# A change to a kernel

A Trainium2 kernel in raw Bass for eight cores. Each change is traced through the code before it is run; then its result is given, and at the end why.

## The inputs

From the reference program:

~~~python
kernel_name = 'mk_flamingo_gated_d2_seqx_r8_7586e9'
~~~

The reference program's inputs, by name, type and shape, before any split over the cores:

~~~text
x: float32 [64, 64, 256]
ctx_512: float32 [64, 64, 64]
g_xattn: float32 [2]
g_ffn: float32 [2]
L0_ffn_gate_w: float32 [1024, 256]
L0_ffn_gate_b: float32 [1024]
L0_ffn_val_w: float32 [1024, 256]
L0_ffn_val_b: float32 [1024]
L0_ffn_out_w: float32 [256, 1024]
L0_ffn_out_b: float32 [256]
L1_xattn_Wq: float32 [2048, 256]
L1_xattn_w_kc_q: float32 [16, 128, 192]
L1_xattn_w_kc_kv: float32 [16, 128, 64]
L1_xattn_W_qr: float32 [16, 192, 64]
L1_xattn_W_kr: float32 [16, 64, 64]
L1_xattn_Wo: float32 [256, 2048]
L1_ffn_gate_w: float32 [8, 256]
L1_ffn_gate_b: float32 [8]
L1_ffn_bias: float32 [8]
L1_ffn_w1: float32 [8, 176, 256]
L1_ffn_b1: float32 [8, 176]
L1_ffn_w2: float32 [8, 256, 176]
L1_ffn_b2: float32 [8, 256]
~~~

## The kernel

This version passes the check below. Parts that the changes do not touch are left out, as marked.

~~~python
from contextlib import ExitStack
import numpy as np
import concourse.bass as bass
from concourse import mybir
ALU = mybir.AluOpType
ACT = mybir.ActivationFunctionType
AX = mybir.AxisListType
F32 = mybir.dt.float32
F16 = mybir.dt.float16
BF16 = mybir.dt.bfloat16
U16 = mybir.dt.uint16
CORES = 8
P = 128
ALL_BATCH, SEQ, D = 64, 64, 256
BATCH = ALL_BATCH // CORES
TILES = BATCH * SEQ // P
CD = 64
EPS = 1e-5
HID = 1024
# ... lines 20 to 22 left out
PAIRS1 = HEADS1 // 2
GROUP = 4
GROUPS = HEADS1 // GROUP
EXPERTS, EH = 8, 176
EB = EXPERTS * EH // P
ROUND0 = 1536.0
MAGIC = float(2 ** 23 + 0x6600)
BIG = float(1.5 * 2 ** 23)
S_Q = 2.0 ** 6
S_K = 2.0 ** 4
S_L = 2.0 ** 6
S_P = 8.0
S_R = 2.0 ** 20
GATES = 32
WARM = 12
# ... lines 38 to 44 stand in the diff
    return {name: slice(int(a), int(b)) for name, a, b in zip(sizes, at[:-1], at[1:])}, int(at[-1])
def in_order(*stages):
    items = [(number, n, i, len(numbers)) for n, (work, numbers) in enumerate(stages) for i, number in enumerate(numbers)]
    for number, n, i, count in sorted(items):
        if count == 1:
            stages[n][0]()
        else:
            stages[n][0](i, i % 2)
def build(nc, d, out):
    with ExitStack() as ctx:
        def sb(name, shape, dt=F32):
            return ctx.enter_context(nc.sbuf_tensor(name, shape, dt))
        def sem(name):
            return ctx.enter_context(nc.semaphore(name))
        xs = sb("xs", [P, TILES, D])
# ... lines 60 to 62 left out
        khT = sb("khT", [P, BATCH, SEQ], F16)
        klT = sb("klT", [P, BATCH, SEQ], F16)
        early_at, n_early = offsets(EARLY)
        tables_at, n_tables = offsets(TABLES)
        late_at, n_late = offsets(LATE)
        halves_at, n_halves = offsets(HALVES)
        early = sb("early", [P, n_early])
        tables = sb("tables", [P, n_tables])
        late = sb("late", [P, n_late])
        halves = sb("halves", [P, n_halves], U16)
        graw, idf, rowhalf = (early[:, early_at[n]] for n in ("g", "ident", "rowhalf"))
        kvmask = early[:, early_at["kvmask"]].bitcast(F16)
        lomask = early[:, early_at["lomask"]].rearrange("p (b k) -> p b k", b=2)
        cosT, sinT, cosN, sinN = (tables[:, tables_at[n]] for n in ("cosT", "sinT", "cosN", "sinN"))
        before = late[:, late_at["before"]].rearrange("p (a b) -> p a b", a=8)
        rowsel, gb, gbias, b1c, bo = (late[:, late_at[n]] for n in ("rowsel", "gb", "gbias", "b1", "bo"))
        gwT = late[:, late_at["gwT"]].rearrange("p (c e) -> p c e", c=2)
        b2f = late[0:3 * GATES, late_at["b2"]]
        bgvf = late[0:16, late_at["bgv"]]
# ... lines 82 to 89 stand in the diff
        half = sb("half", [P, 1])
        ones_sum = sb("ones_sum", [P, P])
        gam = sb("gam", [P, 4])
        rgam = sb("rgam", [P, 4])
        wabs = sb("wabs", [P, 3])
        wgv = sb("wgv", [P, 2, 2 * HID], BF16)
        wow = sb("wow", [P, 8, D], BF16)
        bgv = sb("bgv", [6, 2 * HID], BF16)
        rcol = sb("rcol", [16, 2])
        bpart = sb("bpart", [16, 3, P], BF16)
        wA = sb("wA", [P, 2, HEADS1 * CD])
        wB = sb("wB", [P, PAIRS1, D])
        warm = wA[:, 0, 0:256].bitcast(F16)
        w1T = sb("w1T", [P, 2, EXPERTS * EH])
        w2T = sb("w2T", [P, EB, D])
        gb8 = sb("gb8", [P, EXPERTS])
        b2s = sb("b2s", [3 * GATES, 3, D], BF16)
# ... lines 107 to 113 stand in the diff
            def __init__(self, at):
                self.at = at
            def take(self, shape, dt=F32, rows=P):
                n = int(np.prod(shape))
                words = n if dt == F32 else (n + 1) // 2
                a = arena[0:rows, self.at:self.at + words]
                self.at += words + words % 2
                assert self.at <= ARENA
                if dt != F32:
                    a = a.bitcast(dt)
                names = "abcdef"[:len(shape)]
                if len(shape) > 1:
                    a = a.rearrange(f"p ({' '.join(names)}) -> p {' '.join(names)}", **dict(zip(names, shape)))
                return a
        class Norm:
            bn, agg, var, rstd, shift, xn = (sem(f"ln_{n}") for n in ("bn", "agg", "var", "rstd", "shift", "xn"))
            def __init__(self, layer, mem, scale):
                self.base = layer * TILES
# ... lines 132 to 134 left out
                self.out = mem.take([2, D])
        def stats(v, ln, x_ready, left=()):
# ... lines 137 to 152 left out
            def variance(t, p):
                v.wait_ge(ln.agg, ln.base + t + 1)
                v.tensor_scalar(ln.ve[:, p, :], ln.mv[:, p, 1:2], EPS, ln.scale ** -2, ALU.add, ALU.mult).then_inc(ln.var, 1)
            return sums, moments, variance
        def rstd(g, ln):
            def f(t, p):
# ... lines 159 to 163 left out
                g.tensor_scalar(ln.sh[:, p, :], ln.mv[:, p, 0:1], ln.rs[:, p, :], -1.0, ALU.mult, ALU.mult).then_inc(ln.shift, 1)
# ... lines 165 to 176 left out
        ld_early, ld_tables, ld_late, ld_halves, ld_x0, ld_x, ld_ctx, ld_kT, ld_kTs, ld_w0, ld_w1, ld_w2, ld_bias = (sem(f"ld_{n}") for n in (
            "early", "tables", "late", "halves", "x0", "x", "ctx", "kT", "kTs", "w0", "w1", "w2", "bias"))
        warm_done, init_done, tanh_done, gate_done, g_done = sem("warm_done"), sem("init_done"), sem("tanh_done"), sem("gate_done"), sem("g_done")
        k_hi, k_lo, b2_done, b2_joined = (sem(n) for n in ("k_hi", "k_lo", "b2_done", "b2_joined"))
        q_abs, q_sum, q_gam, q_rg, q_r1, q_r2, q_bf, q_bias = (
            sem(f"q_{n}") for n in ("abs", "sum", "gam", "rg", "r1", "r2", "bf", "bias"))
        m_ld = [sem("m_ld0"), sem("m_ld1")]
        m_ez = sem("m_ez")
        m_u, m_ue, m_v, m_ve, m_a, m_ah, m_b, m_bh = (
            sem(f"m_{n}") for n in ("u", "ue", "v", "ve", "a", "ah", "b", "bh"))
        m1 = Arena(0)
        ln1 = Norm(0, m1, S_Q)
        qA = m1.take([2, 2, 4, SEQ], F16)
        qB = m1.take([2, 2, 4, SEQ], F16)
        kA = m1.take([2, 2, 8, SEQ], F16)
        kB = m1.take([2, 2, 8, SEQ], F16)
# ... lines 193 to 198 left out
        (a_qt, a_qe, a_qb, a_ql, a_kx, a_ky, a_kb, a_p1, a_mx, a_mt, a_nm, a_s, a_exp, a_vx, a_pv, a_oe, a_o, a_rec, a_att,
         a_x, a_vz) = (sem(f"a_{n}") for n in (
             "qt", "qe", "qb", "ql", "kx", "ky", "kb", "p1", "mx", "mt", "nm", "s", "exp", "vx", "pv", "oe", "o", "rec", "att",
             "x", "vz"))
        m0 = Arena(m1.at)
        dq_in = m0.take([2, GROUP, 2, RR], rows=QC)
        et_in = m0.take([2, GROUP // 2, 2, CD])
        cq_in = m0.take([2, GROUP, 2, KD], rows=QC)
        wq_in = m0.take([2, GROUP, D])
        ckv_in = m0.take([2, GROUP, CD])
        wo_in = m0.take([2, GROUP, D])
        usb = m0.take([GROUP // 2, KD])
        vsb = m0.take([GROUP, CD])
        m3 = Arena(0)
        ln3 = Norm(2, m3, 1.0)
        xT3 = m3.take([2, 2, P])
        qa = m3.take([2, 2, PAIRS1, P], F16)
# ... lines 216 to 233 stand in the diff
        m2.at = ffn_at
        sil = m2.take([2, HID])
        val = m2.take([2, HID])
        hm = m2.take([2, HID])
        ln2 = Norm(1, m2, 1.0)
        gx = m2.take([2, 4])
        sg = m2.take([2, 2])
        xm = m2.take([2, D])
# ... lines 242 to 244 left out
        rqT = m2.take([2, P], BF16, rows=6)
        gh = m2.take([2, 4])
        hqT = m2.take([2, 8, P], BF16)
        xb = m2.take([2, D])
        (f_ab, f_c1, f_c2, f_c3, f_sc, f_xm, f_rq, f_tr, f_xe, f_gp, f_vp, f_sil, f_h, f_ha, f_h1, f_h2,
         f_hm, f_ht, f_he, f_o, f_xb, f_x) = (sem(f"f_{n}") for n in (
             "ab", "c1", "c2", "c3", "sc", "xm", "rq", "tr", "xe", "gp", "vp", "sil", "h", "ha", "h1",
             "h2", "hm", "ht", "he", "o", "xb", "x"))
        m5 = Arena(m2.at)
# ... lines 254 to 269 left out
        cT16 = m4.take([2, P], BF16, rows=3 * GATES)
        hf = m4.take([2, EB * P])
        sh4 = m4.take([2, EB * P])
        (e_tr, e_te, e_hf, e_sc, e_s1, e_rt, e_md, e_th, e_rk, e_cc, e_ct, e_cte, e_h, e_sl, e_cb2, e_y, e_x,
         e_out) = (sem(f"e_{n}") for n in (
# ... lines 275 to 277 left out
        CHUNKS4 = [(0, 4), (4, 8), (8, EB)]
# ... lines 279 to 286 left out
        def keys_high(engine, t):
            return engine.tensor_tensor(kA[:, t % 2], khT[:, bass.ts(t, 2), :].unsqueeze(2).broadcast_to([P, 2, 8, SEQ]),
                                        kvmask.unsqueeze(1).unsqueeze(3).broadcast_to([P, 2, 8, SEQ]), ALU.mult)
        block = ctx.enter_context(nc.Block())
        @block.sync
        def _(sp):
# ... lines 293 to 312 left out
            sp.dma_start(late[:, :], d["late"]).then_inc(ld_late, 16)
            sp.dma_start(halves[:, :], d["halves"]).then_inc(ld_halves, 16)
# ... lines 315 to 317 left out
            for row, part in enumerate((0, 1, 2, 0, 1, 0)):
                sp.dma_start(bgv[row:row + 1, :].rearrange("o (r n) -> o r n", r=16), bpart[:, part, :]).then_inc(ld_bias, 16)
# ... lines 320 to 322 left out
            for t in range(TILES):
                sp.wait_ge(e_x, t + 1)
                sp.dma_start(out[bass.ts(t, P), :], xs[:, t, :]).then_inc(e_out, 16)
            sp.wait_ge(e_out, 16 * TILES)
        @block.gpsimd
        def _(g):
# ... lines 329 to 339 left out
            def bias_scale():
                g.wait_ge(ld_late, 16)
                g.wait_ge(q_rg, 1)
                for k in range(2):
                    g.tensor_scalar(rcol[:, k:k + 1], rowsel[0:16, k:k + 1], rgam[0:16, k:k + 1], None, ALU.mult).then_inc(q_bias, 1)
                g.wait_ge(q_bias, 2)
                g.tensor_tensor(rcol[:, 0:1], rcol[:, 0:1], rcol[:, 1:2], ALU.add).then_inc(q_bias, 1)
                g.wait_ge(q_bias, 3)
                g.tensor_scalar(bgvf, bgvf, rcol[:, 0:1], None, ALU.mult).then_inc(q_bias, 1)
            def bias_parts(n, p):
                g.wait_ge(q_bias, 4 + 2 * n)
                g.tensor_copy(bpart[:, n, :], bgvf).then_inc(q_bias, 1)
                if n < 2:
                    g.wait_ge(q_bias, 5 + 2 * n)
                    g.tensor_tensor(bgvf, bgvf, bpart[:, n, :], ALU.subtract).then_inc(q_bias, 1)
# ... lines 355 to 360 left out
            def a_keys(t, p):
# ... lines 362 to 367 left out
                g.tensor_tensor(kB[:, p], src.unsqueeze(2).broadcast_to([P, 2, 8, SEQ]),
                                lomask.unsqueeze(3).broadcast_to([P, 2, 8, SEQ]), ALU.mult).then_inc(a_kb, 1)
            def a_values(t, p):
# ... lines 371 to 375 left out
                g.tensor_tensor(vx[:, p].rearrange("t n (k i) -> t n k i", k=2)[:, :, :, 0:8],
                                ctx2[:, bass.ts(t, 2), :].rearrange("t b (n k i) -> t (b n) k i", n=4, k=2),
                                rowhalf.unsqueeze(1).unsqueeze(3).broadcast_to([P, 8, 2, 8]),
                                ALU.mult).then_inc(a_vx, 1)
            def f_rparts(t, p):
# ... lines 381 to 386 left out
                g.tensor_tensor(rres[:, p, 0:1], r, rpart[:, p, 0:1], ALU.subtract).then_inc(f_rq, 1)
# ... lines 388 to 390 left out
                g.tensor_tensor(rres[:, p, 1:2], rres[:, p, 0:1], rpart[:, p, 3:4], ALU.subtract).then_inc(f_rq, 1)
                g.wait_ge(f_rq, 5 * t + 4)
                g.tensor_copy(rpart[:, p, 5:6], rres[:, p, 1:2]).then_inc(f_rq, 1)
            def f_round(t, p):
# ... lines 395 to 399 left out
                g.tensor_scalar(hm[:, p], val[:, p], gh[:, p, 2:3], MAGIC, ALU.mult, ALU.add).then_inc(f_hm, 1)
            def f_xbias(t, p):
                if t == 0:
                    g.wait_ge(gate_done, 2)
                g.wait_ge(a_x, t + 1)
                if t >= 2:
                    g.wait_ge(f_x, t - 1)
                g.tensor_tensor(xb[:, p], xs[:, t, :], bo, ALU.add).then_inc(f_xb, 1)
            def zero_blocks(n, p):
                tiles = bass.ts(n % 2, TILES // 2)
# ... lines 410 to 413 left out
            def router_bias():
                g.wait_ge(ld_late, 16)
                g.tensor_tensor(gb8[:, :], gb, gbias, ALU.add).then_inc(g_done, 1)
            def b2_parts(n, p):
                if n == 0:
                    g.wait_ge(ld_late, 16)
# ... lines 420 to 422 left out
                if n < 2:
                    g.wait_ge(b2_done, 2 * n + 1)
                    g.tensor_tensor(b2f, b2f, b2s[:, n, :], ALU.subtract).then_inc(b2_done, 1)
            def table(x):
                return x.unsqueeze(1).broadcast_to([P, BATCH, x.shape[1]])
            def l_keys(step, p):
                if step == 0:
                    g.wait_ge(ld_kT, 16)
                    g.wait_ge(ld_tables, 16)
                    g.tensor_tensor(kt1, kT[:, :, :], table(cosT), ALU.mult).then_inc(l_k1, 1)
                elif step == 1:
                    g.wait_ge(ld_kTs, 16)
                    g.wait_ge(ld_tables, 16)
                    g.tensor_tensor(kt2, kTs[:, :, :], table(sinT), ALU.mult).then_inc(l_k2, 1)
                else:
                    g.wait_ge(l_k1, 1)
                    g.wait_ge(l_k2, 1)
                    g.tensor_tensor(kt1, kt1, kt2, ALU.add).then_inc(l_k3, 1)
            def l_values(step, p):
                if step == 0:
# ... lines 443 to 445 left out
                    g.tensor_tensor(kt1, ctx2[:, :, :], table(cosN), ALU.mult).then_inc(l_v1, 1)
                elif step == 1:
# ... lines 448 to 450 left out
                    for h in range(2):
                        lo = slice(32 * h, 32 * h + 32)
                        hi = slice(32 - 32 * h, 64 - 32 * h)
                        last = g.tensor_tensor(kt2[:, :, lo], ctx2[:, :, hi], table(sinN[:, lo]), ALU.mult)
                    last.then_inc(l_v2, 1)
                else:
                    g.wait_ge(l_v1, 1)
                    g.wait_ge(l_v2, 1)
                    g.tensor_tensor(kt1, kt1, kt2, ALU.add).then_inc(l_v3, 1)
            def e_comb(t, p):
# ... lines 461 to 465 left out
                g.tensor_scalar(comb[:, p], th4[:, p], 1.0, None, ALU.add).then_inc(e_cc, 1)
                g.wait_ge(e_cc, 7 * t + 1)
                g.tensor_tensor(comb[:, p], comb[:, p], half4[:, p], ALU.mult).then_inc(e_cc, 1)
                g.wait_ge(e_cc, 7 * t + 2)
                g.tensor_copy(cpart[:, p, :, 0:8], comb[:, p].unsqueeze(1).broadcast_to([P, 3, EXPERTS])).then_inc(e_cc, 1)
                g.wait_ge(e_cc, 7 * t + 3)
                g.tensor_tensor(cres[:, p, 0], comb[:, p], cpart[:, p, 0, 0:8], ALU.subtract).then_inc(e_cc, 1)
                g.wait_ge(e_cc, 7 * t + 4)
                g.tensor_copy(cpart[:, p, :, 8:16], cres[:, p, 0].unsqueeze(1).broadcast_to([P, 3, EXPERTS])).then_inc(e_cc, 1)
                g.wait_ge(e_cc, 7 * t + 5)
                g.tensor_tensor(cres[:, p, 1], cres[:, p, 0], cpart[:, p, 0, 8:16], ALU.subtract).then_inc(e_cc, 1)
                g.wait_ge(e_cc, 7 * t + 6)
                g.tensor_copy(cpart[:, p, :, 16:24], cres[:, p, 1].unsqueeze(1).broadcast_to([P, 3, EXPERTS])).then_inc(e_cc, 1)
# ... lines 479 to 500 left out
        def _(a):
# ... lines 502 to 553 left out
            def f_xevac(t, p):
# ... lines 555 to 558 left out
                a.activation(xqT[:, p], bank[0][:, 0:P].bitcast(F16).rearrange("p (c n) -> p c n", c=2),
                             ACT.Copy, bias=-ROUND0)
                a.activation(rqT[:, p], bank[0][0:6, 2 * P:2 * P + P // 2].bitcast(BF16), ACT.Copy).then_inc(f_xe, 1)
            def f_silu(j):
                def f(t, p):
# ... lines 564 to 569 left out
                    a.activation(sil[:, p, j * 512:(j + 1) * 512], bank[GATE2[j]][:, :], ACT.Silu, scale=sg[:, p, 0:1]).then_inc(f_sil, 1)
                return f
            def f_hevac(t, p):
# ... lines 573 to 575 left out
                a.activation(hqT[:, p], bank[6][:, :].bitcast(F16).rearrange("p (c n) -> p c n", c=8),
# ... lines 577 to 590 left out
            def l_qevac(j):
                def f(t, p):
                    if t >= 2 and j == 0:
                        a.wait_ge(l_s, 2 * t - 2)
# ... lines 595 to 598 left out
            def l_nmax(t, p):
                a.wait_ge(l_mt, t + 1)
                if t >= 2:
                    a.wait_ge(l_s, 2 * t - 2)
                a.activation(nm3[:, p], bank[3][0:16, 0:P], ACT.Copy, scale=-1.0, bias=S_P * S_L * S_K).then_inc(l_nm, 1)
            def l_exps(b):
                def f(t, p):
                    a.wait_ge(l_s, 2 * t + b + 1)
                    if t >= 2:
                        a.wait_ge(l_pv, 2 * t + b - 3)
                    if t >= 2 and b == 0:
                        a.wait_ge(l_sum, t - 1)
                    a.activation(PT3[:, p, b], bank[4][:, :], ACT.Exp, scale=1.0 / (S_L * S_K)).then_inc(l_exp, 1)
                return f
            def l_revac(b):
                def f(t, p):
                    a.wait_ge(l_rb, 2 * t + b + 1)
                    if t:
                        a.wait_ge(l_c, 2 * t + b - 1)
                    a.activation(rb3[:, b], bank[6][:, :], ACT.Copy).then_inc(l_re, 1)
# ... lines 619 to 635 left out
            def e_silu(c):
                def f(t, p):
                    j0, j1 = CHUNKS4[c]
                    if t == 0 and c == 0:
                        a.wait_ge(ld_late, 16)
# ... lines 641 to 689 left out
        def _(pe):
# ... lines 691 to 701 left out
            def u_product(g, p):
# ... lines 703 to 707 left out
                for pair in range(GROUP // 2):
                    for c in range(2):
                        for r in range(2):
                            h = 2 * pair + r
                            last = pe.matmul(bank[2][RR * r:RR * r + RR, pair * KD:(pair + 1) * KD], dq_in[:, p, h, c, :], cq_in[:, p, h, c, :],
                                             start=(c == 0), stop=(c == 1))
                last.then_inc(m_u, 1)
            def v_product(g, p):
                pe.wait_ge(m_ue, g + 1)
                for pair in range(GROUP // 2):
                    last = pe.matmul(bank[2][:, pair * 2 * CD:(pair + 1) * 2 * CD], usb[:, pair, :],
                                     et_in[:, p, pair].rearrange("p r i -> p (r i)"), start=True, stop=True)
# ... lines 720 to 727 left out
            def b_product(g, p):
                pe.wait_ge(m_ah, g + 1)
                for h in range(GROUP):
                    r = h % 2
                    last = pe.matmul(bank[2][CD * r:CD * r + CD, (h // 2) * D:(h // 2 + 1) * D], ckv_in[:, p, h, :], wo_in[:, p, h, :],
# ... lines 733 to 763 left out
            def a_scores(j):
                def f(t, p):
# ... lines 766 to 773 left out
                    for c in range(2):
                        pair = 2 * (j % 2) + c
                        dst = bank[4 + j % 2][:, c * D:(c + 1) * D]
                        pe.matmul(dst, kA[:, p, b, 2 * pair:2 * pair + 2, :].rearrange("p k n -> p (k n)"),
                                  qA[:, p, b].rearrange("p g n -> p (g n)"), start=True, stop=False)
                        last = pe.matmul(dst, kB[0:80, p, b, 2 * pair:2 * pair + 2, :].rearrange("p k n -> p (k n)"),
# ... lines 780 to 782 left out
            def a_weighted(j):
                def f(t, p):
# ... lines 785 to 790 left out
                    for c in range(2):
                        pair = 2 * (j % 2) + c
                        dst = bank[6][32 * pair:32 * pair + 32, :].rearrange("p (g b n) -> p g b n", g=4, b=2)
                        last = pe.matmul(dst[:, :, b], vx[:, p, 4 * b + pair, :],
                                         PT1[:, p, j, c * D:(c + 1) * D].rearrange("p (g n) -> p g n", g=4), start=True, stop=True)
# ... lines 796 to 806 left out
            def f_trans(t, p):
# ... lines 808 to 811 left out
                else:
                    pe.wait_ge(ld_halves, 16)
                    pe.wait_ge(a_qe, TILES)
                    pe.wait_ge(a_ql, TILES)
                q = xm[:, p, :].bitcast(F16).rearrange("p (n two) -> p n two", two=2)[:, :, 0]
                dst = bank[0][:, 0:P].bitcast(F16)
                for c in range(2):
                    pe.transpose(dst[:, c * P:(c + 1) * P], q[:, c * P:(c + 1) * P], id16)
                pe.transpose(bank[0][0:6, 2 * P:2 * P + P // 2].bitcast(BF16), rpart[:, p, :], idb).then_inc(f_tr, 1)
            def f_prod(k, j):
                made, done, into = ((f_gp, f_sil, GATE2), (f_vp, f_h, VAL2))[k]
                def f(t, p):
# ... lines 824 to 826 left out
                    else:
                        pe.wait_ge(q_bf, k + 1)
                        pe.wait_ge(ld_bias, 96)
                        if k == 0 and j == 0:
                            pe.wait_ge(a_mx, 4 * TILES)
                        elif k == 0:
                            pe.wait_ge(a_nm, TILES)
                        else:
                            pe.wait_ge(a_exp, 4 * TILES)
                    dst = bank[into[j]][:, :]
                    cols = slice(k * HID + j * 512, k * HID + (j + 1) * 512)
                    for c in range(2):
                        pe.matmul(dst, xqT[:, p, c, :], wgv[:, c, cols], start=(c == 0), stop=False)
                    pe.matmul(dst, rqT[:, p], bgv[:, cols], start=False, stop=True).then_inc(made, 1)
                return f
            def f_htrans(t, p):
# ... lines 843 to 845 left out
                else:
                    pe.wait_ge(ld_halves, 16)
                    pe.wait_ge(a_oe, TILES)
                q = hm[:, p, :].bitcast(F16).rearrange("p (n two) -> p n two", two=2)[:, :, 0]
                dst = bank[6][:, :].bitcast(F16)
                for c in range(8):
                    last = pe.transpose(dst[:, c * P:(c + 1) * P], q[:, c * P:(c + 1) * P], id16)
                last.then_inc(f_ht, 1)
            def f_outp(t, p):
# ... lines 855 to 857 left out
                else:
                    pe.wait_ge(q_bf, 3)
                    pe.wait_ge(a_att, TILES)
                for c in range(8):
                    last = pe.matmul(bank[7][:, 0:D], hqT[:, p, c, :], wow[:, c, :], start=(c == 0), stop=(c == 7))
                last.then_inc(f_o, 1)
            def l_trans(t, p):
# ... lines 865 to 867 left out
                else:
                    pe.wait_ge(f_xe, TILES)
# ... lines 870 to 872 left out
            def l_query(j):
                def f(t, p):
# ... lines 875 to 879 left out
                    else:
                        pe.wait_ge(m_ah, GROUPS)
                        pe.wait_ge(f_sil, 2 * TILES)
                    for k in range(4):
                        pair = 4 * j + k
                        for c in range(2):
                            last = pe.matmul(bank[1][:, k * P:(k + 1) * P], wA[:, c, pair * P:(pair + 1) * P], xT3[:, p, c, :],
# ... lines 887 to 899 left out
                        for k in range(4):
                            last = pe.matmul(bank[2][64 * b:64 * b + 64, k * P:(k + 1) * P],
                                             qa[:, p, 0, 4 * j + k, 64 * b:64 * b + 64], kbd[:, t, 0, b], start=True, stop=True)
                    last.then_inc(l_p1, 1)
                return f
            def l_maxT(t, p):
                pe.wait_ge(l_mx, 2 * t + 2)
                if t:
                    pe.wait_ge(l_nm, t)
                else:
                    pe.wait_ge(f_sil, 2 * TILES)
                pe.transpose(bank[3][0:16, 0:P], mx3[:, p], idf).then_inc(l_mt, 1)
            def l_scores(b):
                def f(t, p):
                    if b == 0:
                        pe.wait_ge(l_nm, t + 1)
                        pe.wait_ge(l_kl, 2)
                        pe.wait_ge(l_ql, 2 * t + 2)
                    if 2 * t + b:
                        pe.wait_ge(l_exp, 2 * t + b)
                    else:
                        pe.wait_ge(ld_halves, 16)
                        pe.wait_ge(f_h, 2 * TILES)
                    dst = bank[4][:, :].rearrange("p (k n) -> p k n", k=8)
                    for n, (kp, qp) in enumerate(((0, 0), (0, 1), (1, 0))):
                        pe.matmul(dst, kbd[:, t, kp, b], qa[:, p, qp, :, 64 * b:64 * b + 64], start=(n == 0), stop=False)
                    for k in range(PAIRS1):
                        last = pe.matmul(bank[4][:, 64 * k:64 * k + 64], sel1[:, k, :], nm3[:, p, 64 * b:64 * b + 64],
                                         start=False, stop=(k == PAIRS1 - 1))
                    last.then_inc(l_s, 1)
                return f
            def l_sums(t, p):
                pe.wait_ge(l_exp, 2 * t + 2)
                if t:
# ... lines 934 to 948 stand in the diff
                    else:
                        pe.wait_ge(f_he, TILES)
                    for k in range(PAIRS1):
                        last = pe.matmul(bank[6][:, 64 * k:64 * k + 64], selr[:, k, :], rr3[:, p, 64 * b:64 * b + 64],
                                         start=True, stop=True)
                    last.then_inc(l_rb, 1)
                return f
            def l_weighted(b):
                def f(t, p):
                    if b == 0:
                        pe.wait_ge(l_vh, 2)
                    if 2 * t + b:
                        pe.wait_ge(l_c, 2 * t + b)
                    else:
                        pe.wait_ge(f_h, 2 * TILES)
                    pe.wait_ge(l_exp, 2 * t + b + 1)
                    pe.matmul(bank[5][:, :], vbd[:, t, b], PT3[:, p, b], start=True, stop=True).then_inc(l_pv, 1)
                return f
            def l_outp(part):
                def f(t, p):
                    if part == 0:
                        pe.wait_ge(l_c, 2 * t + 2)
                        if t:
                            pe.wait_ge(l_x, t)
                        else:
                            pe.wait_ge(f_x, TILES)
                    for k in range(4 * part, 4 * part + 4):
                        last = pe.matmul(bank[7][:, 0:D], cT[:, p, k, :], wB[:, k, :], start=(k == 0), stop=(k == PAIRS1 - 1))
                    if part == 1:
                        last.then_inc(l_o, 1)
                return f
            def e_trans(t, p):
# ... lines 981 to 983 left out
                else:
                    pe.wait_ge(l_qe, 2 * TILES)
                    pe.wait_ge(l_ql, 2 * TILES)
# ... lines 987 to 989 left out
            def e_score(t, p):
# ... lines 991 to 993 left out
                else:
                    pe.wait_ge(ld_late, 16)
                    pe.wait_ge(l_mx, 2 * TILES)
                for c in range(2):
                    last = pe.matmul(bank[2][:, 0:8], xT4[:, p, c, :], gwT[:, c, :], start=(c == 0), stop=(c == 1))
                last.then_inc(e_sc, 1)
            def e_combT(t, p):
# ... lines 1001 to 1005 left out
                else:
                    pe.wait_ge(l_x, TILES)
                pe.transpose(bank[7][0:3 * GATES, 0:P // 2].bitcast(BF16), cpart[:, p].rearrange("n r e -> n (r e)"), idb).then_inc(e_ct, 1)
            def e_hid(c):
                def f(t, p):
# ... lines 1011 to 1015 left out
                    elif n4 == 0:
                        pe.wait_ge(ld_w1, 16)
                        pe.wait_ge(l_rc, TILES)
                    else:
                        pe.wait_ge(l_exp, 2 * TILES)
# ... lines 1021 to 1026 left out
            def e_spread(c):
                def f(t, p):
# ... lines 1029 to 1036 left out
                    elif n4 == 0:
                        pe.wait_ge(l_te, TILES)
                    else:
                        pe.wait_ge(l_c, 2 * TILES)
                    for j in range(j0, j1):
                        last = pe.matmul(bank[SPREAD4[(p + c) % 2]][:, (j - j0) * P:(j - j0 + 1) * P], sel3[:, j, :], cT16[0:3 * EXPERTS, p],
# ... lines 1043 to 1045 left out
            def e_outp(c):
                def f(t, p):
# ... lines 1048 to 1051 left out
                    elif c == 0:
                        pe.wait_ge(ld_w2, 16)
                        pe.wait_ge(b2_joined, 2)
                        pe.wait_ge(l_rb, 2 * TILES)
                        pe.wait_ge(l_re, 2 * TILES)
                    if c == 0:
                        pe.matmul(bank[6][:, 0:D], cT16[:, p], b2s[:, 0, :], start=True, stop=False)
                    for j in range(j0, j1):
                        last = pe.matmul(bank[6][:, 0:D], hf[:, p, j * P:(j + 1) * P], w2T[:, j, :], start=False, stop=(j == EB - 1))
# ... lines 1061 to 1120 left out
        def _(v):
# ... lines 1122 to 1127 left out
            def k_low():
                v.wait_ge(k_hi, 1)
                v.scalar_tensor_tensor(klT[0:64, :, :], kT[0:64], S_K, khT[0:64, :, :], ALU.mult, ALU.subtract).then_inc(k_lo, 1)
            def scales():
                v.wait_ge(q_sum, 1)
                v.tensor_scalar(gam[:, 0:3], bank[2][:, 0:3], 1.0 / (HID * D), 1e-5, ALU.mult, ALU.max).then_inc(q_gam, 1)
                v.wait_ge(q_gam, 1)
                v.reciprocal(rgam[:, 0:3], gam[:, 0:3]).then_inc(q_rg, 1)
            def ternary_clip(k, p):
                v.wait_ge(q_rg, 1)
                v.tensor_scalar(wraw[:, k], wraw[:, k], rgam[:, k:k + 1], 1.0, ALU.mult, ALU.min).then_inc(q_r1, 1)
            def ternary_round(k, p):
                v.wait_ge(q_r1, k + 1)
                v.tensor_scalar(wraw[:, k], wraw[:, k], -1.0, BIG, ALU.max, ALU.add).then_inc(q_r2, 1)
            def output_gates():
                v.wait_ge(tanh_done, 1)
                v.wait_ge(ld_late, 16)
                v.wait_ge(q_gam, 1)
                v.tensor_scalar(gam[:, 3:4], gam[:, 2:3], gT[:, 2:3], None, ALU.mult).then_inc(gate_done, 1)
                v.tensor_scalar(bo, bo, gT[:, 2:3], None, ALU.mult).then_inc(gate_done, 1)
                v.tensor_scalar(g3s[:, 0:1], gT[:, 1:2], 1.0, None, ALU.mult).then_inc(gate_done, 1)
                v.tensor_scalar(g3s[:, 1:2], gT[:, 3:4], 1.0, None, ALU.mult).then_inc(gate_done, 1)
# ... lines 1150 to 1154 left out
            def b2_rows():
                v.wait_ge(b2_done, 5)
                for n in (1, 2):
                    rows = slice(GATES * n, GATES * n + GATES)
                    v.tensor_copy(b2s[rows, 0, :], b2s[rows, n, :]).then_inc(b2_joined, 1)
# ... lines 1160 to 1173 left out
            def a_qlow(t, p):
# ... lines 1175 to 1177 left out
                v.tensor_tensor(qA[64:128, p].rearrange("p b g n -> p g b n"),
                                bank[0][0:64, :].rearrange("p (g b n) -> p g b n", g=4, b=2),
                                qA[0:64, p].rearrange("p b g n -> p g b n"), ALU.subtract).then_inc(a_ql, 1)
            def a_final(t, p):
# ... lines 1182 to 1186 left out
                v.reciprocal(rec, o[:, :, :, 8:9]).then_inc(a_rec, 1)
                v.wait_ge(a_rec, t + 1)
                att = att1[:, p].rearrange("p (k g) i -> p g k i", g=4)
                v.tensor_tensor(att, o[:, :, :, 0:8], rec.broadcast_to([P, 4, 8, 8]), ALU.mult).then_inc(a_att, 1)
                v.wait_ge(a_att, t + 1)
                v.scalar_tensor_tensor(xs[:, t, :], att1[:, p].rearrange("p h i -> p (h i)"), gT[:, 0:1], xs[:, t, :],
                                       ALU.mult, ALU.add).then_inc(a_x, 1)
# ... lines 1194 to 1196 left out
            def f_xclip(t, p):
                v.wait_ge(f_ab, t + 1)
                v.tensor_scalar(gx[:, p, 1:2], gx[:, p, 0:1], 1e-5, 1.0 / 127.0, ALU.max, ALU.mult).then_inc(f_c1, 1)
            def f_xscale(t, p):
# ... lines 1201 to 1203 left out
                if t >= 2:
                    v.wait_ge(f_rq, 5 * t - 5)
                    v.wait_ge(f_xm, t - 1)
                    v.wait_ge(f_sil, 2 * t - 2)
                    v.wait_ge(f_h, 2 * t - 2)
                v.reciprocal(gx[:, p, 2:3], gx[:, p, 1:2]).then_inc(f_c2, 1)
                v.tensor_scalar(sg[:, p, :], gam[:, 0:2], gx[:, p, 1:2], None, ALU.mult).then_inc(f_sc, 1)
            def f_xround(t, p):
# ... lines 1212 to 1214 left out
                v.tensor_scalar(xm[:, p, :], ln2.out[:, p, :], gx[:, p, 2:3], MAGIC, ALU.mult, ALU.add).then_inc(f_xm, 1)
            def f_value(j):
                def f(t, p):
# ... lines 1218 to 1220 left out
                    part_j = slice(j * 512, (j + 1) * 512)
                    v.wait_ge(f_sil, 2 * t + j + 1)
                    v.wait_ge(f_vp, 2 * t + j + 1)
                    v.scalar_tensor_tensor(val[:, p, part_j], bank[VAL2[j]][:, :], sg[:, p, 1:2], sil[:, p, part_j],
                                           ALU.mult, ALU.mult).then_inc(f_h, 1)
                return f
            def f_hscale(t, p):
# ... lines 1228 to 1233 left out
                v.tensor_scalar(gh[:, p, 1:2], gh[:, p, 0:1], 1e-5, 1.0 / 127.0, ALU.max, ALU.mult).then_inc(f_h1, 1)
                v.wait_ge(f_h1, t + 1)
                v.reciprocal(gh[:, p, 2:3], gh[:, p, 1:2]).then_inc(f_h2, 1)
                if t == 0:
                    v.wait_ge(gate_done, 1)
                v.tensor_scalar(gh[:, p, 3:4], gh[:, p, 1:2], gam[:, 3:4], None, ALU.mult).then_inc(f_c3, 1)
            def f_final(t, p):
                v.wait_ge(f_o, t + 1)
# ... lines 1242 to 1251 stand in the diff
            def l_max(j):
                def f(t, p):
                    if t >= 2 and j == 0:
                        v.wait_ge(l_mt, t - 1)
                    v.wait_ge(l_p1, 2 * t + j + 1)
                    v.tensor_reduce(mx3[:, p, 8 * j:8 * j + 8], bank[2][:, :].rearrange("p (k n) -> p k n", k=8),
                                    AX.X, ALU.max).then_inc(l_mx, 1)
                return f
            def l_qlow(j):
                def f(t, p):
                    v.wait_ge(l_qe, 2 * t + j + 1)
                    v.scalar_tensor_tensor(qa[:, p, 1, 4 * j:4 * j + 4].rearrange("p k n -> p (k n)"), bank[1][:, :],
                                           S_L, qa[:, p, 0, 4 * j:4 * j + 4].rearrange("p k n -> p (k n)"),
                                           ALU.mult, ALU.subtract).then_inc(l_ql, 1)
                return f
            def l_rsum(step):
                def f(t, p):
                    if step == 0:
# ... lines 1270 to 1286 stand in the diff
                    if t >= 2 and b == 0:
                        v.wait_ge(l_o, t - 1)
                    v.wait_ge(l_re, 2 * t + b + 1)
                    v.wait_ge(l_pv, 2 * t + b + 1)
                    v.scalar_tensor_tensor(cT[:, p, :, 64 * b:64 * b + 64], bank[5][:, :].rearrange("p (k n) -> p k n", k=PAIRS1),
                                           1.0 / (S_R * S_K), rb3[:, b].rearrange("p (k n) -> p k n", k=PAIRS1),
                                           ALU.mult, ALU.mult).then_inc(l_c, 1)
                return f
            def l_final(t, p):
                if t == 0:
                    v.wait_ge(gate_done, 4)
                v.wait_ge(l_o, t + 1)
                v.scalar_tensor_tensor(xs[:, t, :], bank[7][:, 0:D], g3s[:, 0:1], xs[:, t, :], ALU.mult, ALU.add).then_inc(l_x, 1)
            def e_route(t, p):
                if t == 0:
                    v.wait_ge(ld_late, 16)
# ... lines 1303 to 1306 left out
                v.tensor_tensor(sc4[:, p], bank[2][:, 0:8], gb8[:, :], ALU.add).then_inc(e_s1, 1)
# ... lines 1308 to 1313 left out
                v.tensor_tensor(eq[:, p], eq[:, p], before, ALU.mult).then_inc(e_rt, 1)
                v.wait_ge(e_rt, 7 * t + 3)
                v.tensor_tensor(gt[:, p], gt[:, p], eq[:, p], ALU.add).then_inc(e_rt, 1)
                v.wait_ge(e_rt, 7 * t + 4)
                v.tensor_reduce(rank[:, p], gt[:, p], AX.X, ALU.add).then_inc(e_rt, 1)
                v.wait_ge(e_rt, 7 * t + 5)
                v.tensor_scalar(half4[:, p], rank[:, p], 1.5, 0.5, ALU.is_lt, ALU.mult).then_inc(e_rt, 1)
                v.wait_ge(e_rt, 7 * t + 6)
                v.tensor_tensor(es4[:, p], half4[:, p], sc4[:, p], ALU.mult).then_inc(e_rt, 1)
                v.wait_ge(e_rt, 7 * t + 7)
                v.tensor_reduce(mid4[:, p], es4[:, p], AX.X, ALU.add).then_inc(e_md, 1)
# ... lines 1325 to 1327 left out
                v.tensor_scalar(dif4[:, p], sc4[:, p], mid4[:, p], None, ALU.subtract).then_inc(e_rk, 1)
            def e_scale(c):
                def f(t, p):
# ... lines 1331 to 1335 left out
                    v.tensor_tensor(hf[:, p, j0 * P:j1 * P], sh4[:, p, j0 * P:j1 * P], bank[SPREAD4[(p + c) % 2]][:, 0:(j1 - j0) * P],
                                    ALU.mult).then_inc(e_hf, 1)
                return f
            def e_final(t, p):
                v.wait_ge(e_y, 3 * t + 3)
                v.scalar_tensor_tensor(xs[:, t, :], bank[6][:, 0:D], g3s[:, 1:2], xs[:, t, :], ALU.mult, ALU.add).then_inc(e_x, 1)
            sums1, moments1, variance1 = stats(v, ln1, None)
            sums2, moments2, variance2 = stats(v, ln2, a_x)
            sums3, moments3, variance3 = stats(v, ln3, f_x, [(a_x, TILES)])
            sums4, moments4, variance4 = stats(v, ln4, l_x, [(f_x, TILES), (l_kl, 2), (l_vh, 2)])
            in_order(
# ... lines 1347 to 1363 left out
                (ternary_clip, (46, 47, 53)),
                (ternary_round, (48, 49, 57)),
                (moments2, (50, 68, 71, 90)),
                (variance2, (52, 69, 72, 91)),
                (f_xmax, (62, 73, 76, 94)),
                (f_xclip, (63, 74, 78, 95)),
                (f_xscale, (64, 75, 83, 96)),
                (f_xround, (65, 77, 84, 97)),
# ... lines 1372 to 1378 stand in the diff
                (moments3, (100, 109, 119, 127)),
                (variance3, (101, 110, 120, 128)),
                (l_qlow(0), (114, 124, 135, 148)),
                (l_max(0), (121, 130, 140, 150)),
                (l_qlow(1), (122, 132, 143, 155)),
                (l_max(1), (123, 133, 145, 157)),
                (l_rsum(0), (136, 152, 164, 178)),
                (l_rsum(1), (137, 153, 165, 179)),
# ... lines 1387 to 1398 left out
def packed(sizes, parts, dtype):
    at, n = offsets(sizes)
    whole = np.zeros((P, n), dtype)
    for name, part in parts.items():
        part = np.asarray(part)
        whole[:part.shape[0], at[name]] = part.reshape(part.shape[0], -1)
    return whole
def constants():
    r = np.arange(P)
    one16, oneb = np.uint16(0x3C00), np.uint16(0x3F80)
    heads = ((r[:, None] % 64) // 8 == np.arange(8)[None, :]).astype(np.uint16)
    early = dict(ident=np.eye(P, dtype=np.float32),
                 kvmask=(one16 * heads).view(np.float32),
                 rowhalf=(r[:, None] // 64 == np.arange(2)[None, :]).astype(np.float32))
    lomask = np.zeros((P, 2, 8), np.float32)
# ... lines 1414 to 1418 left out
    f = np.float32
    inv = (f(1.0) / np.power(f(10000.0), np.arange(0, CD, 2, dtype=f) / f(CD), dtype=f)).astype(f)
    freqs = np.arange(SEQ, dtype=f)[:, None] * inv[None, :]
    sin = np.repeat(np.sin(freqs), 2, axis=-1).astype(f)
    cos = np.repeat(np.cos(freqs), 2, axis=-1).astype(f)
    sign = np.where(np.arange(CD) < CD // 2, -1, 1).astype(f)
    def both(a):
        return (S_K * np.tile(a, (2, 1))).astype(f)
    tables = dict(cosN=both(cos), sinN=both(sin * sign), cosT=both(cos.T), sinT=both((sin * sign).T))
    late = {}
# ... lines 1429 to 1445 stand in the diff
           L1_ffn_gate_w, L1_ffn_gate_b, L1_ffn_bias, L1_ffn_w1, L1_ffn_b1, L1_ffn_w2, L1_ffn_b2):
    import concourse.bacc as bacc
    from concourse.bass_utils import run_bass_kernel_spmd
    def rows(a):
        return np.broadcast_to(np.asarray(a)[None, :], (P, len(a)))
    def heads(a, *order):
        a = np.asarray(a).transpose(0, *order)
        return a.reshape(GROUPS, GROUP, *a.shape[1:]).swapaxes(1, 2)
    early, tables, late, halves = constants()
    early["g"] = rows(np.concatenate([np.asarray(g_xattn), np.asarray(g_ffn)]))
    late.update(
        gb=rows(L1_ffn_gate_b), gbias=rows(L1_ffn_bias), b1=np.asarray(L1_ffn_b1).reshape(EB, P).T,
        gwT=np.asarray(L1_ffn_gate_w).T.reshape(2, P, EXPERTS).transpose(1, 0, 2), bo=rows(L0_ffn_out_b),
        b2=np.tile(np.concatenate([np.asarray(L1_ffn_b2)] * 3 + [np.zeros((GATES - 3 * EXPERTS, D), np.float32)]), (3, 1)),
        bgv=np.concatenate([np.asarray(L0_ffn_gate_b), np.asarray(L0_ffn_val_b)]).reshape(16, P))
# ... lines 1461 to 1463 left out
    whole = dict(
        early=packed(EARLY, early, np.float32), tables=packed(TABLES, tables, np.float32), late=packed(LATE, late, np.float32), halves=packed(HALVES, halves, np.uint16),
        w0=np.stack([columns(L0_ffn_gate_w), columns(L0_ffn_val_w), columns(L0_ffn_out_w)]),
        Wq=heads(np.asarray(L1_xattn_Wq).reshape(HEADS1, KD, D), 1, 2), Dq=heads(np.asarray(L1_xattn_W_qr).reshape(HEADS1, 2, QC, RR), 2, 1, 3), ET=heads(L1_xattn_W_kr, 2, 1).reshape(GROUPS, RR, GROUP // 2, 2, CD).swapaxes(2, 3),
        Cq=heads(np.asarray(L1_xattn_w_kc_q).reshape(HEADS1, KD, 2, QC), 3, 2, 1),
        Ckv=heads(L1_xattn_w_kc_kv, 1, 2), Wo=heads(np.asarray(L1_xattn_Wo).T.reshape(HEADS1, KD, D), 1, 2),
        w1T=np.asarray(L1_ffn_w1).reshape(EXPERTS * EH, D).T.reshape(2, P, EXPERTS * EH).transpose(1, 0, 2),
        w2T=np.asarray(L1_ffn_w2).transpose(0, 2, 1).reshape(EB, P, D).transpose(1, 0, 2),
    )
    whole = {k: np.ascontiguousarray(v) for k, v in whole.items()}
    x = np.asarray(x).reshape(CORES, TILES, P, D).transpose(0, 2, 1, 3)
    ctx = np.asarray(ctx_512)
    per_core = []
    for core in range(CORES):
        ctx_core = ctx[core * BATCH:(core + 1) * BATCH]
        ctxT = ctx_core.transpose(2, 0, 1)
        own = dict(x=x[core], ctx=np.tile(ctx_core.transpose(1, 0, 2), (2, 1, 1)), kT=np.tile(ctxT, (2, 1, 1)),
                   kTs=np.tile(np.concatenate([ctxT[CD // 2:], ctxT[:CD // 2]]), (2, 1, 1)))
# ... lines 1482 to 1485 left out
    out = nc.dram_tensor("out", (TILES * P, D), F32, kind="ExternalOutput").ap()
    build(nc, d, out)
    got = run_bass_kernel_spmd(nc, per_core, core_ids=list(range(CORES)))
    return np.concatenate([r["out"] for r in got.results]).reshape(ALL_BATCH, SEQ, D)
~~~

## The check

Each version is built for the chip and then run in the instruction-level simulator with its race detector on. The run must end, and the outputs must be finite and agree with the reference within bounds. A version can fail by a data race, a semaphore race, a deadlock, NaN or inf, wrong values, a read of memory that it has not written, or a refusal by the build. The simulator fills memory that was never written with NaN and refuses most reads of bytes that still belong to an earlier tile.

## Change 1, to the kernel above

~~~diff
--- before.py
+++ after.py
@@ -38,7 +38,7 @@
 EARLY = dict(g=4, ident=P, kvmask=4, rowhalf=2, lomask=16)
 TABLES = dict(cosT=SEQ, sinT=SEQ, cosN=CD, sinN=CD)
 LATE = dict(before=64, rowsel=2, gb=EXPERTS, gbias=EXPERTS,
-            b1=EB, gwT=2 * EXPERTS, bo=D, b2=D, bgv=P, cnt=PAIRS1 * 16)
+            b1=EB, gwT=2 * EXPERTS, bo=D, b2=D, bgv=P, cnt=PAIRS1 * 32, lowrow=1)
 HALVES = dict(id16=P, idb=P, sel1=PAIRS1 * P, selr=PAIRS1 * P, sel3=EB * P)
 def offsets(sizes):
     at = np.cumsum([0] + list(sizes.values()))
@@ -82,8 +82,9 @@
         id16 = halves[:, halves_at["id16"]].bitcast(F16)
         idb = halves[:, halves_at["idb"]].bitcast(BF16)
         sel1 = halves[0:16, halves_at["sel1"]].bitcast(BF16).rearrange("p (a b) -> p a b", a=PAIRS1)
-        selr = halves[0:48, halves_at["selr"]].bitcast(F16).rearrange("p (a b) -> p a b", a=PAIRS1)
+        selr = halves[:, halves_at["selr"]].bitcast(F16).rearrange("p (a b) -> p a b", a=PAIRS1)
         sel3 = halves[0:24, halves_at["sel3"]].bitcast(BF16).rearrange("p (a b) -> p a b", a=EB)
+        lowrow = late[:, late_at["lowrow"]]
         cnt = late[:, late_at["cnt"]].rearrange("p (a b) -> p a b", a=PAIRS1)
         gT = sb("gT", [P, 4])
         g3s = sb("g3s", [P, 2])
@@ -107,7 +108,7 @@
         cpart = sb("cpart", [P, 2, 3, GATES], BF16)
         kbd = sb("kbd", [P, TILES, 2, 2, P], F16)
         vbd = sb("vbd", [P, TILES, 2, P])
-        ARENA = 30128
+        ARENA = 29504
         arena = sb("arena", [P, ARENA])
         bank = [ctx.enter_context(nc.psum_tensor(f"bank{i}", [P, 512], F32)) for i in range(8)]
         class Arena:
@@ -216,18 +217,19 @@
         mx3 = m3.take([2, HEADS1])
         nm3 = m3.take([2, P], BF16, rows=16)
         PT3 = m3.take([2, 2, 512])
-        rs3 = m3.take([2, P], rows=16)
-        rr3 = m3.take([2, P], F16, rows=48)
+        rs3 = m3.take([2, P])
+        rh3 = m3.take([2, P], F16)
+        rr3 = m3.take([2, P], F16)
         rb3 = m3.take([2, 512])
         assert m3.at <= m1.at
         m3.at = m1.at
         cT = m3.take([2, PAIRS1, P])
         (l_tr, l_te, l_qa, l_qe, l_ql, l_bz, l_k1, l_k2, l_k3, l_kh, l_kl, l_v1, l_v2, l_v3, l_vh, l_p1, l_mx, l_mt,
-         l_nm, l_s, l_exp, l_pv, l_sum, l_rc, l_rh, l_rl, l_rb, l_re, l_c, l_o, l_x,
-         l_z) = (sem(f"l_{n}") for n in (
+         l_nm, l_s, l_exp, l_pv, l_sum, l_rc, l_rh, l_rl, l_rb, l_re, l_c, l_o,
+         l_x) = (sem(f"l_{n}") for n in (
              "tr", "te", "qa", "qe", "ql", "bz", "k1", "k2", "k3", "kh", "kl", "v1", "v2", "v3", "vh", "p1", "mx",
              "mt", "nm", "s", "exp", "pv", "sum", "rc", "rh", "rl", "rb", "re", "c",
-             "o", "x", "z"))
+             "o", "x"))
         m2 = Arena(max(m0.at, m3.at))
         ffn_at = m2.at
         wraw = m2.take([3, 8 * D])
@@ -934,15 +936,16 @@
                     pe.wait_ge(l_rc, t)
                 else:
                     pe.wait_ge(ld_late, 16)
+                    pe.wait_ge(f_sil, 2 * TILES)
                 for b in range(2):
                     for k in range(PAIRS1):
-                        last = pe.matmul(bank[3][32:48, 64 * b:64 * b + 64], cnt[:, k, :], PT3[:, p, b, 64 * k:64 * k + 64],
-                                         start=(k == 0), stop=(k == PAIRS1 - 1))
+                        rows = slice(32 * (k % 4), 32 * (k % 4) + 32)
+                        last = pe.matmul(bank[3][rows, P + 64 * b:P + 64 * b + 64], cnt[:, k, :], PT3[:, p, b, 64 * k:64 * k + 64],
+                                         start=(k < 4), stop=(k >= 4))
                 last.then_inc(l_sum, 1)
             def l_recips(b):
                 def f(t, p):
                     if b == 0:
-                        pe.wait_ge(l_rh, t + 1)
                         pe.wait_ge(l_rl, t + 1)
                     if 2 * t + b:
                         pe.wait_ge(l_re, 2 * t + b)
@@ -1242,10 +1245,6 @@
                 v.wait_ge(f_xb, t + 1)
                 v.wait_ge(f_c3, t + 1)
                 v.scalar_tensor_tensor(xs[:, t, :], bank[7][:, 0:D], gh[:, p, 3:4], xb[:, p], ALU.mult, ALU.add).then_inc(f_x, 1)
-            def l_zero():
-                v.wait_ge(a_x, TILES)
-                for p in range(2):
-                    v.memset(rr3[:, p], 0.0).then_inc(l_z, 1)
             def l_keys_low(r, p):
                 v.wait_ge(l_kh, r + 1)
                 v.tensor_tensor(key_blocks(1, r), own_rows(kt1, r), key_blocks(0, r), ALU.subtract).then_inc(l_kl, 1)
@@ -1270,17 +1269,17 @@
                         if t >= 2:
                             v.wait_ge(l_rl, t - 1)
                         v.wait_ge(l_sum, t + 1)
-                        v.reciprocal(rs3[:, p], bank[3][32:48, 0:P]).then_inc(l_rc, 1)
+                        v.reciprocal(rs3[:, p], bank[3][:, P:2 * P]).then_inc(l_rc, 1)
                     elif step == 1:
                         v.wait_ge(l_rc, t + 1)
+                        v.tensor_copy(rh3[:, p], rs3[:, p]).then_inc(l_rh, 1)
+                    else:
+                        v.wait_ge(l_rh, t + 1)
                         if t == 0:
-                            v.wait_ge(l_z, 2)
+                            v.wait_ge(ld_late, 16)
                         if t >= 2:
                             v.wait_ge(l_rb, 2 * t - 2)
-                        v.tensor_scalar(rr3[0:16, p], rs3[:, p], S_R, None, ALU.mult).then_inc(l_rh, 1)
-                    else:
-                        v.wait_ge(l_rh, t + 1)
-                        v.scalar_tensor_tensor(rr3[32:48, p], rs3[:, p], S_R, rr3[0:16, p], ALU.mult, ALU.subtract).then_inc(l_rl, 1)
+                        v.scalar_tensor_tensor(rr3[:, p], rh3[:, p], lowrow, rs3[:, p], ALU.mult, ALU.add).then_inc(l_rl, 1)
                 return f
             def l_context(b):
                 def f(t, p):
@@ -1372,7 +1371,6 @@
                 (b2_rows, (66,)),
                 (f_value(0), (81, 88, 102, 111)),
                 (f_value(1), (82, 92, 103, 112)),
-                (l_zero, (86,)),
                 (f_hscale, (87, 93, 104, 113)),
                 (f_final, (98, 106, 116, 125)),
                 (sums3, (99, 108, 118, 126)),
@@ -1429,17 +1427,23 @@
     late["before"] = np.broadcast_to((np.arange(8)[None, :] < np.arange(8)[:, None]).astype(f), (P, 8, 8))
     late["rowsel"] = (r[:16, None] // 8 == np.arange(2)[None, :]).astype(f)
     sel1 = np.zeros((16, PAIRS1, P), np.uint16)
-    cnt = np.zeros((P, PAIRS1, 16), np.float32)
+    selr = np.zeros((P, PAIRS1, P), np.uint16)
+    cnt = np.zeros((P, PAIRS1, 32), np.float32)
     for pair in range(PAIRS1):
+        group, at = 32 * (pair % 4), 2 * (pair // 4)
         for k in range(2):
             sel1[2 * pair + k, pair, 64 * k:64 * k + 64] = 1
-            cnt[64 * k:64 * k + 64, pair, 2 * pair + k] = 1
+            for row in (at + k, at + k + 4):
+                selr[group + row, pair, 64 * k:64 * k + 64] = 1
+                cnt[64 * k:64 * k + 64, pair, row] = 1.0 / S_R
+    cnt[0:64, 0:4, 8:] = 1.0 / S_R
+    late["cnt"] = cnt
+    late["lowrow"] = np.where((r % 32 >= 4) & (r % 32 < 8), -1.0, 0.0).astype(np.float32)[:, None]
     unit = np.arange(EB * P) // EH
     sel3 = np.tile((unit[None, :] == np.arange(8)[:, None]).astype(np.uint16).reshape(8, EB, P), (3, 1, 1))
     eye = np.eye(P, dtype=np.uint16)
-    halves = dict(id16=eye * one16, idb=eye * oneb, sel1=sel1 * oneb, selr=np.concatenate([sel1, np.zeros_like(sel1), sel1]) * one16,
+    halves = dict(id16=eye * one16, idb=eye * oneb, sel1=sel1 * oneb, selr=selr * one16,
                   sel3=sel3 * oneb)
-    late["cnt"] = cnt
     return early, tables, late, halves
 def kernel(x, ctx_512, g_xattn, g_ffn, L0_ffn_gate_w, L0_ffn_gate_b, L0_ffn_val_w, L0_ffn_val_b, L0_ffn_out_w,
            L0_ffn_out_b, L1_xattn_Wq, L1_xattn_w_kc_q, L1_xattn_w_kc_kv, L1_xattn_W_qr, L1_xattn_W_kr, L1_xattn_Wo,
~~~

### Trace

**Step 1, the hunks in order.**
- `LATE`: `cnt` grows from `PAIRS1 * 16` to `PAIRS1 * 32`, and `lowrow=1` is new.
- Views: `selr` covers 128 partitions instead of 48, and `lowrow` is a [P, 1] slice of `late`.
- `ARENA` goes from 30128 to 29504 words.
- `m3`: `rs3` and `rr3` take all rows, `rh3` is new, and semaphore `l_z` is gone.
- `l_sums`: eight matmuls per `b` go to four 32-partition groups of bank 3, columns `P + 64 * b`. A wait on `f_sil` is added. `l_recips` loses its `l_rh` wait.
- `l_zero` is removed, from its definition and from the order.
- `l_rsum`: the reciprocal covers 128 rows, then a copy to `rh3`, then a combination through `lowrow`.
- `constants`: new `selr`, `cnt` and `lowrow`.

**Step 2, space.** `late` grows by 8*16 + 1 = 129 words, 516 bytes. `arena` shrinks by 624 words, 2496 bytes, so SBUF use falls. `take` advances by columns whatever `rows` is, so only `rh3` adds words to `m3`: 2*128 F16 is 128 words. After `ln3` the printed takes are 512 + 2048 + 32 + 128 + 2048 + 256 + 128 + 128 + 1024 = 6304 words. `m1` holds 3072 words in `qA` to `kB`, and the rest of it is left out, so `assert m3.at <= m1.at` cannot be fully summed. The peak against 29504 is also left out. `m3.at = m1.at` resets the pointer, so the later arenas do not move.

**Step 3, does every row of the reciprocal's input get written?** For k = 0, rows 0:32; k = 3, rows 96:128; k = 4 returns to 0:32. Columns 128:192 are written for b = 0 and 192:256 for b = 1. That is exactly `bank[3][:, P:2 * P]`. Each group starts with k < 4 and ends with k + 4. The `start` for b = 1 clears quadrant bits after the b = 0 group has finished, and clears no data. No half-open group is overwritten.

**Step 4, are unused rows zero, giving inf?** In a group, pair g uses rows 0, 1, 4, 5, and pair g + 4 uses rows 2, 3, 6, 7. Rows 8 to 31 come from `cnt[0:64, 0:4, 8:] = 1.0 / S_R`, a positive sum of exponentials from pair g. Every reciprocal is finite.

**Step 5, values.** The sum is scaled by 2^-20, so `rs3` holds S_R/sum directly, as the old multiplication by `S_R` gave. With a bias of 8 and 64 keys the sum is near e^8 to 64*e^8, so `rs3` is about 5 to 352, inside F16. In rows 0 to 3 `lowrow` is 0 and `rr3` is the rounded value. In rows 4 to 7 it is `rs3 - rh3`, the remainder. `selr` puts ones at `group + at + k` and four rows further on, so each product adds high and low for the right head. Pair 7, for instance, takes group 96, at = 2: rows 98 and 102 for k = 0. `l_context` still divides by `S_R * S_K`. The numbers agree.

**Step 6, does dropping `l_zero` and `l_rh` leave bytes unwritten or unordered?** The zeroed gap rows are now all written by the last stage, so the memset is not needed. `l_rl` follows `l_rh` through `v.wait_ge(l_rh, t + 1)`, so PE's single wait covers both. For reuse at t = 2, `rs3` waits `l_rl` >= 1, `rr3` waits `l_rb` >= 2, and `rh3` is rewritten after the same `l_rl` wait. `lowrow` is behind `v.wait_ge(ld_late, 16)`. No printed wait on `l_z` remains. These close.

**Step 7, operands.** The reciprocal has one PSUM input. The combination reads two SBUF tensors and a pointer scalar, all from partition 0. The column groups start at 0, 32, 64 and 96, each 32 rows. All are legal.

**Step 8, who else uses bank 3 now that the sums enter quadrant 0?** PE's `l_maxT` does `pe.transpose(bank[3][0:16, 0:P], ...)` and ACT's `l_nmax` reads `bank[3][0:16, 0:P]`. The old sums sat in rows 32:48, another quadrant. The new ones share quadrant 0 at other columns. The Trainium skill's PSUM page says that two engines on one bank and quadrant at once collide even at disjoint columns, reads against reads included. Byte separation therefore does not close this.

Same tile: `l_sums(t)` waits `l_exp` >= 2t + 2, which follows `l_s`, which follows `l_nm` >= t + 1. `l_nmax(t)` is over. Closed for equal t.

**Step 9, neighbouring tiles.** `l_maxT(t+1)` waits `l_mx` >= 2t + 4 and `l_nm` >= t + 1. Neither wait names `l_rc`. Can `l_mx` carry the order? On the Vector engine `l_max(1)` stands at 123, 133, 145, 157 and `l_rsum(0)` at 136, 152, 164, 178. For t = 0, `l_max(1)` of tile 1 (133) comes before the reciprocal of tile 0 (136). For t = 1 it is 145 before 152, and for t = 2 it is 157 before 164. So `l_mx` lets the next transpose go before the reciprocal has run, in each of the three cases.

If PE issues `l_sums(0)` and then `l_maxT(1)`, the transpose writes quadrant 0 while the reciprocal reads it, unless a wait that follows the reciprocal, such as `l_rl` in `l_recips(0)`, stands between. If PE issues `l_maxT(1)` first, the reciprocal follows the transpose through `l_sum`. Then `l_nmax(1)` on ACT, released by `l_mt` >= 2, reads quadrant 0 beside PE's `l_sums(0)` and the Vector engine's reciprocal. Only `l_scores(0)` of tile 1, with `pe.wait_ge(l_nm, t + 1)`, placed before `l_sums(0)` would close that.

PE's order list is left out, so neither safe arrangement can be confirmed. The two-tile distance is closed: `l_maxT(2)` needs 145, after the reciprocal at 136.

**Step 10, the added `f_sil` wait.** `l_maxT(0)` already waits `f_sil` >= 2 * TILES on PE, and `l_sums(0)` follows it through `l_exp`. It guards only the earlier layer and gives no order against `l_maxT` or `l_nmax`. It cannot deadlock, being already met. `l_sums(t)` waits `l_rc` >= t, which protects it only from the previous reciprocal.

**Step 11, weighing.** Layout, scaling, reuse and finiteness hold. The open place is quadrant 0 of bank 3: the old row offset kept the sums apart from the transposed maxima, and no printed wait replaces it. The forecast is a PSUM bank conflict between `l_maxT`/`l_nmax` of tile t + 1 and the sums or reciprocal of tile t. It is uncertain because a favourable PE order would close it. The arena bound is the lesser doubt.

Verdict before the run: it fails with a data race (chance of passing: 45 in 100).

### Result

The version failed with a data race.

~~~text
PsumBankConflict: PSUM bank conflict (core 0): Activation READ(bank3) and the earlier PE WRITE(bank3) both use PSUM bank 3, partitions 0-31, and nothing orders them: the earlier instruction is PE instruction #507 and engine Activation is only synchronized with PE instructions through #494.
Prior Instruction I-1541 :  PE Matmult out=[dt.float32@bank3_set+192:[[512, 32], [1, 64]]] in=[dt.float32@arena_set+4022:[[29504, 128], [1, 64]], dt.float32@late_set+877:[[1006, 128], [1, 32]]] start_tensor_calc=False stop_tensor_calc=True tile_size=(128, 32) tile_position=(0, 0) 
Current Instruction I-631 : ACT Activation wait:S[l_mt]>=2 out=[dt.bfloat16@arena_set+6380:[[59008, 16], [1, 128]]] in=[dt.float32@bank3_set:[[512, 16], [1, 128]], 8192, -1, 0] func=ActivationFunctionType.Copy  update:S[l_nm]++1
~~~

## Trying a fix

Step 9 found this: PE #494 is likely `l_maxT(1)`, #507 the thirteenth sums matmul of tile 0, at column 192; ACT's `l_mt` >= 2 read follows #494 but not #507. Bank 6 supplies the separation: `l_re` guards its evacuation, `l_rl` the reciprocal, so the maxima keep bank 3.

~~~diff
--- before.py
+++ after.py
@@ -935,11 +935,12 @@
                 if t:
                     pe.wait_ge(l_rc, t)
+                    pe.wait_ge(l_re, 2 * t)
                 else:
                     pe.wait_ge(ld_late, 16)
-                    pe.wait_ge(f_sil, 2 * TILES)
+                    pe.wait_ge(f_he, TILES)
                 for b in range(2):
                     for k in range(PAIRS1):
                         rows = slice(32 * (k % 4), 32 * (k % 4) + 32)
-                        last = pe.matmul(bank[3][rows, P + 64 * b:P + 64 * b + 64], cnt[:, k, :], PT3[:, p, b, 64 * k:64 * k + 64],
+                        last = pe.matmul(bank[6][rows, P + 64 * b:P + 64 * b + 64], cnt[:, k, :], PT3[:, p, b, 64 * k:64 * k + 64],
                                          start=(k < 4), stop=(k >= 4))
                 last.then_inc(l_sum, 1)
@@ -1270,5 +1271,5 @@
                             v.wait_ge(l_rl, t - 1)
                         v.wait_ge(l_sum, t + 1)
-                        v.reciprocal(rs3[:, p], bank[3][:, P:2 * P]).then_inc(l_rc, 1)
+                        v.reciprocal(rs3[:, p], bank[6][:, P:2 * P]).then_inc(l_rc, 1)
                     elif step == 1:
                         v.wait_ge(l_rc, t + 1)
~~~

Sums in bank 6 start after the previous tile's evacuation, and `l_recips` overwrites them only after `l_rl`, hence after the reciprocal. The maxima no longer share their bank. The new risk is a deadlock if a left-out order puts `l_recips(t-1)` after `l_sums(t)`; the printed Vector numbers, 137 against 152, make that unlikely. No space is added. The arena assertions passed in the failing build, so a hidden numeric or ordering fault is the lesser doubt. Chance of passing: 88 in 100.

The patched version passed the check.

The run confirms that the bank conflict is gone and that the guessed order of `l_recips` does not deadlock; the patched version was not run on a chip. The patch cures the fault: `l_nmax(1)` and the sums of tile 0 no longer share a bank. It adds order: `l_sums` now waits for the previous tile's `l_re`, and tile 0 for `f_he`. A wait in `l_sums` on the next tile's `l_nm`, where there is a next tile and the PE order puts its `l_maxT` first, could instead keep bank 3, untested here.

## Why change 1 failed

The deciding rule rests on the one in the Trainium skill's PSUM page: two engines on one bank and quadrant at once collide even at disjoint columns, and the detector reports such a pair when nothing orders them. Before the change the sums stood in rows 32:48, in another quadrant than the transposed maxima, so their order against `l_nmax` did not matter. A chip would be harmed when the accesses overlap: error 1004, with mostly wrong data in the read (not run).

The trace in hindsight. The forecast was right. Step 8 found the shared quadrant, and step 9 decided the case with its second arrangement: "`l_nmax(1)` on ACT, released by `l_mt` >= 2, reads quadrant 0 beside PE's `l_sums(0)`".

One claim of step 9 is too strong: "Only `l_scores(0)` of tile 1" overlooks ACT's order, also left out. An `l_revac` of tile 0 ahead of `l_nmax(1)` would close that pair too, since it waits `l_rb`, which follows `l_rl` and so the reciprocal; the message shows that no such order held.

Step 9 rested on the left-out PE order, which the message settles: the transpose came before the sums. Its two-tile closure holds, through the `l_rc` wait at 137 before 145. The `l_nmax(1)` and reciprocal pair that it also named needs no order in the patched version, where the reciprocal reads bank 6. The arena doubt of step 2 is settled, since the build produced a program.

To carry over. When a change moves a matmul output into another PSUM bank or 32-partition quadrant, list every engine that touches that bank and quadrant, at any column, and check that waits, direct or through other instructions, order each pair of accesses from different engines, including the next tile's reader.
